# A change to a kernel

A Trainium2 kernel in raw Bass. Each change is traced through the code before it is run; then its result is given, and at the end why.

## The inputs

From the reference program:

~~~python
kernel_name = 'mk_conv_attn_hybrid_d2_conv_nchw512_r2_44bffa'
~~~

The reference program's inputs, by name, type and shape:

~~~text
x: float32 [4, 256, 32, 32]
L0_conv_wq: float32 [32, 256]
L0_conv_wk: float32 [32, 256]
L0_conv_wv: float32 [256, 256]
L0_conv_gamma: float32 [1]
L1_attn_gn_scale: float32 [256]
L1_attn_gn_bias: float32 [256]
L1_attn_w_qkv: float32 [256, 768]
L1_attn_b_qkv: float32 [768]
L1_attn_w_proj: float32 [256, 256]
L1_attn_b_proj: float32 [256]
L1_ffn_Wr: float32 [256, 8]
L1_ffn_br: float32 [8]
L1_ffn_W1: float32 [8, 256, 1024]
L1_ffn_b1: float32 [8, 1024]
L1_ffn_W2: float32 [8, 1024, 256]
L1_ffn_b2: float32 [8, 256]
~~~

## The kernel

This version passes the check below. Parts that the changes do not touch are left out, as marked.

~~~python
from contextlib import ExitStack
import numpy as np
import concourse.bass as bass
from concourse import mybir
F32 = mybir.dt.float32
F32R = mybir.dt.float32r
I32 = mybir.dt.int32
ALU = mybir.AluOpType
ACT = mybir.ActivationFunctionType
AX = mybir.AxisListType
P = 128
B, C, N = 4, 256, 1024
CT = C // P
NB = N // P
HALF = 512
D = 32
NH = C // D
HG = P // D
GROUPS = 32
E, H = 8, 1024
KC = H // P
TB = B * NB
TILES = TB + E - 1
REGION = TB * P + P
QUARTER = N // 4
# ... lines 26 to 28 left out
LN_EPS, GN_EPS = 1e-5, 1e-5
SCALE = float(1.0 / np.sqrt(D))
RSQRT_SEED = float(0x5F3759DF)
class Steps:
    def __init__(self, eng, sem, base=0):
        self.eng, self.sem, self.base, self.n = eng, sem, base, 0
    def did(self, ins):
        self.n += 1
        ins.then_inc(self.sem, 1)
    def wait(self):
        self.eng.wait_ge(self.sem, self.base + self.n)
# ... lines 40 to 43 left out
def rsqrt(nc, steps, out, v, tmp):
    steps.did(nc.vector.tensor_scalar(tmp.bitcast(I32), v.bitcast(I32), 1, None, ALU.logical_shift_right))
    steps.wait()
    steps.did(nc.vector.tensor_scalar(out.bitcast(I32), tmp.bitcast(I32), -1.0, RSQRT_SEED, ALU.mult, ALU.add))
    steps.wait()
    for _ in range(3):
        steps.did(nc.vector.tensor_tensor(tmp, out, out, ALU.mult))
        steps.wait()
        steps.did(nc.vector.scalar_tensor_tensor(tmp, tmp, -0.5, v, ALU.mult, ALU.mult))
        steps.wait()
        steps.did(nc.vector.scalar_tensor_tensor(out, tmp, 1.5, out, ALU.add, ALU.mult))
        steps.wait()
class Phase:
    def __init__(self, nc, ctx, tag):
        self.nc, self.ctx, self.tag = nc, ctx, tag
    def sb(self, name, shape, dt=F32):
        return self.ctx.enter_context(self.nc.sbuf_tensor(self.tag + name, shape, dt))
    def ps(self, name, shape):
        return self.ctx.enter_context(self.nc.psum_tensor(self.tag + name, shape, F32))
# ... lines 63 to 75 left out
def moments(nc, st, mv, bst, pause):
    st.wait()
    nc.vector.memset(pause[:, :], 0.0)
    for j in range(NB):
        st.did(nc.vector.bn_aggr(mv[:, j, :], bst[:, j, :]))
# ... lines 81 to 84 left out
def by_token(nc, dst, src, w, q):
    for j in range(4):
        for t in range(CT):
            last = nc.tensor.matmul(dst[:, j // 2, j % 2 * C:(j % 2 + 1) * C],
# ... lines 89 to 94 stand in the diff
STACK_DMAS = 7
class Heads:
    def __init__(self, nc, ctx, memory):
# ... lines 98 to 102 left out
        self.mrow = [self.sb(f"mrow_{x}", [NB, P], F32R) for x in ("hi", "lo")]
        self.v_stored = sems.sems("v_stored")
        self.stack_in = [sems.sems(f"stack_in{s}") for s in range(SLOTS)]
        self.maxrow_in = [sems.sems(f"maxrow_in{s}") for s in range(SLOTS)]
        self.pe_max, self.pe_maxt, self.a_mrow = sems.sems("pe_max", "pe_maxt", "a_mrow")
        self.v_max, self.v_mh, self.v_mrow = sems.sems("v_max", "v_mh", "v_mrow")
    def sb(self, name, shape, dt=F32):
        return self.memory.enter_context(self.nc.sbuf_tensor("s_" + name, shape, dt, side="right"))
# ... lines 111 to 114 left out
    def loaded(self, sem_of, per, t, j):
        return sem_of[j % SLOTS], (t + j // SLOTS + 1) * per
# ... lines 117 to 120 left out
        for st, parts in zip(self.stk[s], ((q_hi, q_lo, q_hi), (k_hi, k_hi, k_lo))):
# ... lines 122 to 125 left out
    def maxima(self, pe, ps_m, g, s, nb, first=False):
        n_st, m_st = self.stk[s]
        for half in range(2):
            if not first:
                pe.wait_ge(self.v_max, 2 * g + half - 1)
            self.nc.tensor.matmul(ps_m[:, half, :], n_st[0:STACK, nb * P:(nb + 1) * P],
                                  m_st[0:STACK, half * HALF:(half + 1) * HALF], start=True, stop=True).then_inc(self.pe_max, 1)
    def block_max(self, dve, ps_m, g, k, nb):
        for half in range(2):
            dve.wait_ge(self.pe_max, 2 * g + half + 1)
            self.nc.vector.tensor_reduce(self.nmax[k][:, nb, half:half + 1], ps_m[:, half, :], AX.X, ALU.max,
                                         negate=True).then_inc(self.v_max, 1)
    def least(self, dve, t, j, first=False):
        h, nm = SLOTS * t + j, self.nmax[j % 2]
        dve.wait_ge(self.v_max, 2 * NB * (h + 1))
        if not first:
            dve.wait_ge(self.pe_maxt, h)
        self.nc.vector.tensor_reduce(self.nmaxes[:, :], nm[:, :, :], AX.X, ALU.min).then_inc(self.v_mh, 1)
    def max_turn(self, pe, dst, ident, t, j):
        pe.wait_ge(self.v_mh, SLOTS * t + j + 1)
        self.nc.tensor.transpose(dst[0:NB, 0:P], self.nmaxes[:, :], ident[:, :]).then_inc(self.pe_maxt, 1)
    def row_hi(self, act, src, t, j, first=False):
        act.wait_ge(self.pe_maxt, SLOTS * t + j + 1)
        if not first:
            act.wait_ge(*self.loaded(self.maxrow_in, 32, t, j - 1))
        self.nc.scalar.activation(self.mrow[0][:, :], src[0:NB, 0:P], ACT.Copy).then_inc(self.a_mrow, 1)
    def row_lo(self, dve, src, t, j):
        dve.wait_ge(self.a_mrow, SLOTS * t + j + 1)
        self.nc.vector.tensor_tensor(self.mrow[1][:, :], src[0:NB, 0:P], raw(self.mrow[0][:, :]), ALU.subtract).then_inc(self.v_mrow, 1)
    def max_rows(self, sp, t, j):
        sp.wait_ge(self.v_mrow, SLOTS * t + j + 1)
        for part in range(2):
            sp.dma_start(raw(self.stk[j % SLOTS][0][STACK + part:STACK + part + 1, :]),
                         raw(self.mrow[part][:, :])).then_inc(self.maxrow_in[j % SLOTS], 16)
def conv_phase(nc, io, keep, hd):
# ... lines 161 to 174 stand in the diff
        expd = sb("expd", [P, NB, N])
        hi0, lo0 = sb("conv_hi", [2 * D, N], F32R), sb("conv_lo", [2 * D, N], F32R)
        hi = [sb(f"head_hi{s}", [P, N], F32R) for s in range(4)]
        lo = [sb(f"head_lo{s}", [P, N], F32R) for s in range(4)]
        nmax = [sb(f"nmax{k}", [P, NB, 2]) for k in range(2)]
# ... lines 180 to 186 stand in the diff
        gdev, gw, gab = sb("gdev", [P, CT]), sb("gw", [P, CT]), sb("gab", [P, 2, CT])
        ps_e = [ps(f"ps_e{k}", [P, 2, HALF]) for k in range(2)]
        ps_m = ps("ps_m", [P, 2, HALF])
        ps_v = ps("ps_v", [P, 2, HALF])
        turned_max, sums = ps_v[0:2 * NB, 0, 0:P], ps_m[:, 0, 0:CT]
        qk0_in, v0_in, xc_half_in = sem("qk0_in", "v0_in", "xc_half_in")
        consts_in, xc_in, stack_in, maxrow_in = sem("consts_in", "xc_in", "stack_in", "maxrow_in")
        xt_in = [sem(f"xt_in{k}") for k in range(2)]
        spilled, v_stored = sem("spilled"), hd.v_stored
        r_stored = [sem(f"r_stored{k}") for k in range(2)]
        pe_qk0, pe_v0, pe_max, pe_maxt = sem("pe_qk0", "pe_v0", "pe_max", "pe_maxt")
        pe_exp, pe_pv0, pe_lnt, pe_gn, pe_qk1, pe_v1 = sem("pe_exp", "pe_pv0", "pe_lnt", "pe_gn", "pe_qk1", "pe_v1")
        a_hi0, a_v0, a_mrow, a_exp, a_h, a_hi = sem("a_hi0", "a_v0", "a_mrow", "a_exp", "a_h", "a_hi")
        v_set, v_step, v_mh, v_lo0, v_max, v_split = sem("v_set", "v_step", "v_mh", "v_lo0", "v_max", "v_split")
# ... lines 201 to 208 stand in the diff
            (w_v1[:, :, :], io["w_v1"].rearrange("(t p) m -> p t m", p=P)),
            (b_qk1[:, :], io["b_qk1"]), (gnw[:, :, :], io["gnw"]),
            (b_v1[:, :], io["b_v1"].partition_broadcast(P)),
# ... lines 212 to 215 left out
        with nc.Block() as block:
            @block.sync
            def _(sp):
# ... lines 219 to 229 left out
                def max_rows(b):
                    sp.wait_ge(a_mrow, b + 1)
                    for part in range(2):
                        sp.dma_start(raw(stk[b % 2][0][STACK + part:STACK + part + 1, :]),
                                     raw(mrow[part * NB:(part + 1) * NB, :])).then_inc(maxrow_in, 16)
# ... lines 235 to 237 left out
                        image_in(b)
# ... lines 239 to 246 stand in the diff
                                         raw(s[it][:, :])).then_inc(spilled, 16)
                    if b + 2 < B:
                        max_rows(b + 2)
# ... lines 250 to 253 left out
                for half, arrived in enumerate((xc_half_in, xc_in)):
                    cols = slice(half * HALF, (half + 1) * HALF)
# ... lines 256 to 264 left out
                for b in range(B):
# ... lines 266 to 270 left out
                    if b:
                        heads_out(b - 1)
                    else:
                        max_rows(1)
# ... lines 275 to 284 stand in the diff
                    pool.dma_start(x_t[b % 2][:, :, :], io["x_t"][b].rearrange("(j p) c -> p j c", p=P)).then_inc(xt_in[b % 2], 16)
                pool.wait_ge(v0_in, 16)
# ... lines 287 to 293 stand in the diff
                    pool.wait_ge(g_res, 2 * b + 1)
                    nc.gpsimd.tensor_tensor(r[:, :, :], r[:, :, :], over_blocks(b_pr[:, :], NB), ALU.add).then_inc(g_res, 1)
                    pool.wait_ge(g_res, 2 * b + 2)
                    pool.dma_start(io["r_scr"][b].rearrange("(j p) c -> p j c", p=P), r[:, :, :]).then_inc(r_stored[b % 2], 16)
# ... lines 298 to 301 left out
            def _(act):
# ... lines 303 to 313 left out
                def max_rows(b):
                    act.wait_ge(pe_maxt, b + 1)
                    if b:
                        act.wait_ge(maxrow_in, 32 * b)
                    nc.scalar.activation(mrow[:, :], turned_max, ACT.Copy).then_inc(a_mrow, 1)
# ... lines 319 to 326 left out
                def heads_in(b):
                    act.wait_ge(v_gab, b + 1)
                    if b:
                        act.wait_ge(pe_v1, 2 * b)
                    for t in range(CT):
# ... lines 332 to 339 stand in the diff
                        nc.scalar.activation(hi[it][:, :], flat(ps_e[it % 2]), ACT.Identity,
                                             bias=b_qk1[:, it:it + 1]).then_inc(a_hi, 1)
# ... lines 342 to 345 left out
                for b in range(-1, B):
                    if b >= 1:
                        heads_in(b - 1)
                    if b + 1 < B:
                        max_rows(b + 1)
# ... lines 351 to 357 stand in the diff
                    if b == 0:
# ... lines 359 to 384 left out
                def maxima(b, nb):
                    n_st, m_st = stk[b % 2]
                    if nb == 0:
                        pe.wait_ge(stack_in, 96 * b + 96)
                    for half in range(2):
                        if b + nb:
                            pe.wait_ge(v_max, 2 * (b * NB + nb) + half - 1)
                        nc.tensor.matmul(ps_m[:, half, :], n_st[0:STACK, nb * P:(nb + 1) * P],
                                         m_st[0:STACK, half * HALF:(half + 1) * HALF], start=True, stop=True).then_inc(pe_max, 1)
                def max_turn(b):
                    pe.wait_ge(v_split, b + 1)
                    if b == 0:
                        pe.wait_ge(a_v0, PIECES)
                    else:
                        pe.wait_ge(v_res0, NB * b - 1)
                    nc.tensor.transpose(turned_max, raw(msplit[:, :]), ident[:, :]).then_inc(pe_maxt, 1)
# ... lines 401 to 414 left out
                def outputs(b, j):
# ... lines 416 to 418 left out
                    if j >= 2:
                        pe.wait_ge(v_res0, NB * b + j - 1)
# ... lines 421 to 429 stand in the diff
                        for t in range(CT):
                            turn(nc, ps_e[t], lambda j: lnt[:, j, t * P:(t + 1) * P], ident).then_inc(pe_lnt, 1)
# ... lines 432 to 439 stand in the diff
                def heads_qk(b, it):
                    pe.wait_ge(a_h, 2 * b + 2)
                    if it >= 2:
                        pe.wait_ge(v_lo, 4 * b + it - 1)
# ... lines 444 to 464 left out
                for b in range(-1, B):
                    for j in range(NB if b >= 0 else 0):
                        outputs(b, j)
                        if b:
                            for part, n in precedes.get(j, ()):
# ... lines 470 to 475 stand in the diff
                            for part, n in follows.get(j, ()):
# ... lines 477 to 479 left out
                    if b + 1 < B:
# ... lines 481 to 484 left out
                        for m in range(NB):
# ... lines 486 to 504 stand in the diff
                    nc.vector.memset(raw(hd.stk[s][1][STACK:ROWS, :]), 1.0)
# ... lines 506 to 513 left out
                def block_max(b, nb):
                    for half in range(2):
                        dve.wait_ge(pe_max, 2 * (b * NB + nb) + half + 1)
                        nc.vector.tensor_reduce(nmax[b % 2][:, nb, half:half + 1], ps_m[:, half, :], AX.X, ALU.max,
                                                negate=True).then_inc(v_max, 1)
# ... lines 519 to 542 left out
                def first_norm(b):
                    moments(nc, st, mv, bst, pause)
                    st.wait()
                    if b:
                        dve.wait_ge(g_res, 2 * b - 1)
                    layer_norm(nc, st, v_ln, lnt, res[b % 2], mv, var, rstd, tmp)
# ... lines 549 to 582 left out
                def heads_v(b, q):
                    dve.wait_ge(pe_v1, 2 * b + q + 1)
                    if b:
                        dve.wait_ge(v_stored, 16 * b)
                    nc.vector.tensor_tensor(vhead[:, :, 4 * q:4 * q + 4, :].rearrange("p h j d -> p j h d"),
                                            flat(ps_e[q]).rearrange("p (j h d) -> p j h d", h=NH, d=D),
                                            b_v1[:, :].rearrange("p (o h d) -> p o h d", o=1, d=D).to_broadcast([P, 4, NH, D]),
                                            ALU.add).then_inc(v_v1, 1)
# ... lines 591 to 596 stand in the diff
                split_max(0)
                dve.wait_ge(consts_in, all_consts)
# ... lines 599 to 607 stand in the diff
                                split_max(b + 1)
                        residual(b, j)
                        if b:
                            for part, n in follows.get(j, ()):
                                part(b - 1, n)
# ... lines 613 to 631 stand in the diff
        sb, ps, sem = ph.sb, ph.ps, ph.sems
        HEADS = B * NH
        ident, ones = keep["ident"], sb("ones", [P, D])
# ... lines 635 to 639 left out
        vals_t, vals_c, w_pr = keep["vals_t"], keep["vals_c"], keep["w_pr"]
        padding = keep["padding"]
        rc8 = [sb(f"rc8{k}", [P, 4, 2]) for k in range(2)]
        ps_m, ps_e = keep["ps_v0"], [keep["ps_v1"], ps("ps_e1", [P, 2, HALF])]
        ps_o = [ps(f"ps_o{k}", [P, HALF]) for k in range(2)]
        stack_in, maxrow_in = hd.stack_in, hd.maxrow_in
        ones_in = sem("ones_in")
# ... lines 647 to 652 stand in the diff
                  (keep["b_rt"][:, :], io["b_rt"].partition_broadcast(P)),
                  (keep["prior"][:, 0, :], io["region"])]
# ... lines 655 to 662 stand in the diff
                head(HEADS // SLOTS - 1, j, left=SLOTS - 1 - j)
        with nc.Block() as block:
# ... lines 665 to 671 stand in the diff
                    if not first:
                        if left >= SLOTS - 1:
                            sp.wait_ge(pe_exp, NB * h)
# ... lines 675 to 685 stand in the diff
                for name, _ in TABLE_CONSTS:
# ... lines 687 to 691 left out
            def _(pool):
# ... lines 693 to 695 left out
                nc.gpsimd.memset(padding[:, 0:C], 0.0).then_inc(g_zero, 1)
                pool.dma_start(padding[:, C:C + 1].bitcast(I32), io["pad_id"]).then_inc(pad_in, 16)
# ... lines 698 to 704 stand in the diff
                    for m in range(1, ADDED):
# ... lines 706 to 709 left out
                        else:
# ... lines 711 to 716 stand in the diff
                def outputs(t, j):
                    h = SLOTS * t + j
# ... lines 719 to 725 stand in the diff
                        if not first:
# ... lines 727 to 729 left out
                        nc.scalar.activation(expd[:, m, :], flat(ps_e[m % 2]), ACT.Exp, scale=SCALE).then_inc(a_exp, 1)
                        if m == 1 and left >= 1:
                            hd.row_hi(act, ps_o[j % 2], t, j + 1)
                        if m == 3 and not first:
# ... lines 734 to 739 stand in the diff
                stream(act, head)
                outputs(HEADS // SLOTS - 1, SLOTS - 1)
            @block.tensor
            def _(pe):
                nc.tensor.transpose(ps_o[1][:, 0:P], ident[:, :], ident[:, :]).then_inc(pe_ot, 1)
# ... lines 745 to 780 left out
                def project(q):
# ... lines 782 to 784 left out
                    by_token(nc, (ps_m, ps_e[0])[q], vals_c, w_pr, q).then_inc(sems["pe_pr"], 1)
# ... lines 786 to 792 stand in the diff
                            pe.wait_ge(*hd.loaded(maxrow_in, 32, t, j))
# ... lines 794 to 804 left out
                    for c in range(NB // 2):
# ... lines 806 to 809 left out
                        step_scores(2 * c + 1)
# ... lines 811 to 820 stand in the diff
                            if c == 1:
                                if first:
                                    pe.wait_ge(ones_in, 16)
                                if left >= 1:
                                    pe.wait_ge(hd.v_mrow, h + 2)
# ... lines 826 to 839 left out
            def _(dve):
                nc.vector.memset(rc8[0][:, :, :], 0.0).then_inc(v_norm, 1)
                def norm(t, j):
                    h = SLOTS * t + j
                    dve.wait_ge(pe_ot, h + 2)
                    dve.wait_ge(v_norm, h + 1)
# ... lines 846 to 848 left out
                    nc.vector.tensor_tensor(vals_t[:, bass.ds(t, 1), :, j * D:(j + 1) * D].rearrange("p o (q a) d -> p (o q) a d", a=2),
# ... lines 850 to 856 stand in the diff
                        if left >= ahead:
                            hd.block_max(dve, ps_m, NB * h + LEAD + i, (j + ahead) % 2, (i + LEAD) % NB)
                        if i == 1 and left >= 1:
                            hd.least(dve, t, j + 1)
                        if i == 2 and left >= 1:
# ... lines 862 to 867 stand in the diff
    sp.dma_start(keep[f"res{b}"][:, :, :], io["r_scr"][b].rearrange("(j p) c -> p j c", p=P)).then_inc(sems[f"res_in{b}"], 16)
# ... lines 869 to 878 left out
        sb, ps, sem = ph.sb, ph.ps, ph.sems
        ident, b_rt, w_pr, w_rt, vals_t, lnt = (keep[n] for n in ("ident", "b_rt", "w_pr", "w_rt", "vals_t", "lnt"))
        token_id, before, allones, expert_rev = (keep[n] for n in ("token_id", "before", "allones", "expert_rev"))
# ... lines 882 to 885 left out
        vals_c, l2_c, lg = keep["vals_c"], sb("l2_c", [P, CT, N]), sb("lg", [P, QUARTER])
        keep["res2"], keep["res3"] = sb("res2", [P, NB, C]), sb("res3", [P, NB, C])
        res = [keep[f"res{b}"] for b in range(B)]
        bst, mv = sb("bst", [P, NB, 6]), sb("mv", [P, NB, 2])
        pause = sb("pause", [P, 1])
        var, tmp = sb("var", [P, NB]), sb("tmp", [P, NB])
        rstd, shift = [sb(f"rstd{k}", [P, NB]) for k in range(2)], [sb(f"shift{k}", [P, NB]) for k in range(2)]
        ps_v = [keep[f"ps_v{k}"] for k in range(2)]
# ... lines 894 to 901 left out
        a_ln, a_l2t, a_rt = sem("a_ln", "a_l2t", "a_rt")
        v_step, v_res1, v_shift, v_rt = sem("v_step", "v_res1", "v_shift", "v_rt")
# ... lines 904 to 915 left out
                        sp.dma_start(keep["res0"][:, :, :], io["b2"].partition_broadcast(P)).then_inc(sems["bias_in"], 16)
# ... lines 917 to 932 left out
                def normed(b):
                    act.wait_ge(v_shift, b + 1)
                    for half in range(2):
                        for j in range(4 * half, 4 * half + 4):
                            last = nc.scalar.activation(lnt[:, b * NB + j, 0:C], res[b][:, j, :], ACT.Identity,
                                                        scale=rstd[b % 2][:, j:j + 1], bias=shift[b % 2][:, j:j + 1])
                        last.then_inc(a_ln, 1)
# ... lines 940 to 1022 left out
                def step(ins):
                    st.did(ins)
                    st.wait()
# ... lines 1026 to 1084 left out
def expert_phase(nc, io, keep, sems):
    with ExitStack() as ctx:
        def sb(name, shape, dt=F32):
            return ctx.enter_context(nc.sbuf_tensor(name, shape, dt))
        def ps(name, shape):
            return ctx.enter_context(nc.psum_tensor(name, shape, F32))
        def sem(name):
            return ctx.enter_context(nc.semaphore(name))
        w2, prior = keep["w2"], keep["prior"]
        ident = keep["ident"]
# ... lines 1095 to 1109 left out
        t_rows, pause = sb("t_rows", [P, C]), sb("pause", [P, 5])
# ... lines 1111 to 1217 left out
                def step(ins):
                    st.did(ins)
                    st.wait()
# ... lines 1221 to 1345 left out
def program(nc, io):
    for n, shape in (("qk_scr", [2, 2, B * NH, D, N]),
                     ("v_scr", [P, B * NH, NB * D]), ("r_scr", [B, N, C]), ("t_scr", [B * N + P, C]), ("xs_scr", [E * REGION, C + 1])):
        io[n] = nc.dram_tensor(n, shape, F32, kind="Internal").ap()
# ... lines 1350 to 1363 stand in the diff
        until_experts = ctx.enter_context(ExitStack())
        for k in range(2):
            keep[f"ps_v{k}"] = until_experts.enter_context(nc.psum_tensor(f"ps_v{k}", [P, 2, HALF], F32))
        keep["token_id"] = ctx.enter_context(nc.sbuf_tensor("token_id", [P, TB], I32))
# ... lines 1368 to 1370 left out
        keep["pos"] = ctx.enter_context(nc.sbuf_tensor("pos", [P, TB], I32))
# ... lines 1372 to 1383 left out
    part = _np.arange(P)
# ... lines 1385 to 1407 left out
    feed, io = {}, {}
# ... lines 1409 to 1411 left out
        io[name] = nc.dram_tensor(f"in_{name}", a.shape, _mybir.dt.from_np(a.dtype), kind="ExternalInput").ap()
# ... lines 1413 to 1417 left out
~~~

## The check

Each version is built for the chip and then run in the instruction-level simulator with its race detector on. The run must end, and the outputs must be finite and agree with the reference within bounds. A version can fail by a data race, a semaphore race, a deadlock, NaN or inf, wrong values, a read of memory that it has not written, or a refusal by the build. The simulator fills memory that was never written with NaN and refuses most reads of bytes that still belong to an earlier tile.

## Change 1, to the kernel above

~~~diff
--- before.py
+++ after.py
@@ -89,6 +89,15 @@
                                     src[:, t, (4 * q + j) * P:(4 * q + j + 1) * P], w[:, t, :],
                                     start=(t == 0), stop=(t == CT - 1))
     return last
+class Lent:
+    def __init__(self, w2):
+        self.image = [w2[:, e, :, :] for e in range(E)]
+        rows = [im.rearrange("p k c -> p (k c)") for im in self.image]
+        self.x_c, self.h_c = (rows[e].rearrange("p (t n) -> p t n", t=CT) for e in (3, 6))
+        self.res, self.x_t, self.lnt = [self.image[0], self.image[4]], self.image[1:3], self.image[5]
+        self.w_qk1 = rows[7][:, 0:CT * 4 * P].rearrange("p (t g m) -> p t g m", t=CT, g=4)
+        self.w_v1 = rows[7][:, CT * 4 * P:CT * (4 * P + C)].rearrange("p (t m) -> p t m", t=CT)
+        self.b_v1, self.b_pr = rows[7][:, 6 * C:7 * C], rows[7][:, 7 * C:8 * C]
 SLOTS = HG
 LEAD = 2 * NB - 2
 EARLY = 2
@@ -161,14 +170,11 @@
     with ExitStack() as ctx:
         ph = Phase(nc, ctx, "a_")
         sb, ps, sem = ph.sb, ph.ps, ph.sems
-        ident, gmat = keep["ident"], sb("gmat", [P, P])
-        w_qk0, w_v0 = sb("w_qk0", [P, CT, 2 * D]), sb("w_v0", [P, CT, C])
-        w_qk1, w_v1 = sb("w_qk1", [P, CT, 4, P]), sb("w_v1", [P, CT, C])
-        b_qk1, gnw = sb("b_qk1", [P, 4]), sb("gnw", [P, CT, 2])
-        b_v1, b_pr, gamma = sb("b_v1", [P, C]), sb("b_pr", [P, C]), sb("gamma", [P, 1])
-        x_c, x_t = sb("x_c", [P, CT, N]), [sb(f"x_t{k}", [P, NB, C]) for k in range(2)]
-        res, lnt = [sb(f"res{k}", [P, NB, C]) for k in range(2)], sb("lnt", [P, NB, C])
-        h_c = sb("h_c", [P, CT, N])
+        ident, gmat, b_qk1, gnw, bst = (keep[n] for n in ("ident", "gmat", "b_qk1", "gnw", "bst"))
+        lent = Lent(keep["w2"])
+        w_qk0, w_v0, gamma = sb("w_qk0", [P, CT, 2 * D]), sb("w_v0", [P, CT, C]), sb("gamma", [P, 1])
+        w_qk1, w_v1, b_v1, b_pr = lent.w_qk1, lent.w_v1, lent.b_v1, lent.b_pr
+        x_c, x_t, res, lnt, h_c = lent.x_c, lent.x_t, lent.res, lent.lnt, lent.h_c
         vhead = keep["res0"][:, :, :].rearrange("p j c -> p (j c)").rearrange("p (h j d) -> p h j d", h=NH, j=NB)
         val = [sb(f"val{k}", [P, NB, C + 1]) for k in range(2)]
         stk = [[sb(f"stk{k}{x}", [ROWS, N], F32R) for x in "nm"] for k in range(2)]
@@ -180,7 +186,7 @@
         nmaxes, msplit = sb("nmaxes", [P, NB]), sb("msplit", [P, 2 * NB], F32R)
         mrow = sb("mrow", [2 * NB, P], F32R)
         rc, rg = sb("rc", [P, 1]), sb("rg", [P, 1])
-        bst, mv, gst = sb("bst", [P, NB, 6]), sb("mv", [P, NB, 2]), sb("gst", [P, CT, 2, 6])
+        mv, gst = sb("mv", [P, NB, 2]), sb("gst", [P, CT, 2, 6])
         pause = sb("pause", [P, 1])
         var, rstd, tmp = sb("var", [P, NB]), sb("rstd", [P, NB]), sb("tmp", [P, NB])
         mvc, mg = sb("mvc", [P, CT, 2]), sb("mg", [P, CT])
@@ -201,8 +207,9 @@
         v_res0, v_ln, v_gst, v_gd1, v_gdev, v_gab = sem("v_res0", "v_ln", "v_gst", "v_gd1", "v_gdev", "v_gab")
         v_lo, v_v1, v_sums, g_res = sem("v_lo", "v_v1", "v_sums", "g_res")
         PIECES = 4
-        HEAD_BLOCKS = (2, 2, 2, 2, 2, 1, 1, 1, 1)
-        assert sum(HEAD_BLOCKS) == LEAD
+        assert LEAD == 2 * NB - 2
+        def lead(j, amid):
+            return 2 * j - 1 if amid else 2 * j
         consts = [
             (ident[:, :], io["ident"]), (gmat[:, :], io["gmat"]),
             (w_qk1[:, :, :, :], io["w_qk1"].rearrange("(t p) g m -> p t g m", p=P)),
@@ -239,8 +246,6 @@
                 def heads_out(b):
                     for it in range(4):
                         g, k = it // 2, it % 2
-                        if b == B - 1 and it == 3:
-                            hd.max_rows(sp, 0, 0)
                         sp.wait_ge(v_lo, 4 * b + it + 1)
                         for part, s in enumerate((hi, lo)):
                             sp.dma_start(io["qk_scr"][k, part, b * NH + g * HG:b * NH + (g + 1) * HG].rearrange("h d n -> (h d) n"),
@@ -275,10 +280,10 @@
                     if b + 2 < B:
                         stacks(b + 2)
                         next_image(b + 3)
-                heads_out(B - 1)
+                hd.max_rows(sp, 0, 0)
                 for k in range(2):
-                    sp.wait_ge(r_stored[k], 16 * B // 2)
-                sp.wait_ge(spilled, 16 * 8 * B)
+                    sp.wait_ge(r_stored[k], 16 * ((B - k) // 2))
+                sp.wait_ge(spilled, 16 * 8 * (B - 1))
             @block.gpsimd
             def _(pool):
                 def image_in(b):
@@ -287,7 +292,7 @@
                 image_in(0)
                 image_in(1)
                 pool.wait_ge(consts_in, all_consts)
-                for b in range(B):
+                for b in range(B - 1):
                     r = res[b % 2]
                     pool.wait_ge(v_ln, b + 1)
                     nc.gpsimd.tensor_tensor(r[:, :, :], r[:, :, :], lnt[:, :, :], ALU.add).then_inc(g_res, 1)
@@ -332,8 +337,6 @@
                         nc.scalar.activation(h_c[:, t, :], flat(ps_e[t]), ACT.Identity,
                                              scale=gab[:, 0, t:t + 1], bias=gab[:, 1, t:t + 1]).then_inc(a_h, 1)
                     for it in range(4):
-                        if b == B - 1 and it == 3:
-                            hd.row_hi(act, ps_v[:, 0, :], 0, 0, first=True)
                         act.wait_ge(pe_qk1, 4 * b + it + 1)
                         if b:
                             act.wait_ge(spilled, 128 * b)
@@ -351,7 +354,7 @@
                         if b + 2 < B:
                             project(b + 2)
                         exponentials(b + 1, after=(b + 2 < B))
-                heads_in(B - 1)
+                hd.row_hi(act, ps_v[:, 0, :], 0, 0, first=True)
             @block.tensor
             def _(pe):
                 def project(b):
@@ -421,9 +424,17 @@
                     elif b == B - 1:
                         pe.wait_ge(v_res0, NB * b + j - 1)
                     for m in range(NB):
+                        if b == B - 1 and j and m == NB // 2:
+                            head_maxima(lead(j, True))
                         last = nc.tensor.matmul(ps_v[:, j % 2, 0:C + 1], expd[:, m, j * P:(j + 1) * P],
                                                 val[b % 2][:, m, :], start=(m == 0), stop=(m == NB - 1))
                     last.then_inc(pe_pv0, 1)
+                def head_maxima(g):
+                    if g % NB == 0:
+                        pe.wait_ge(*hd.loaded(hd.stack_in, 16 * STACK_DMAS, 0, g // NB))
+                    if g == 0:
+                        pe.wait_ge(v_max, 2 * NB * B)
+                    hd.maxima(pe, ps_m, g, g // NB, g % NB, first=(g == 0))
                 def norms(b, part):
                     if part == 0:
                         pe.wait_ge(v_ln, b + 1)
@@ -432,8 +443,8 @@
                     else:
                         if b + 2 < B:
                             pe.wait_ge(v_max, 2 * (NB * (b + 2) + part + 1))
-                        elif b == B - 1:
-                            pe.wait_ge(hd.v_max, 2 * sum(HEAD_BLOCKS[:part]))
+                        elif b == B - 2:
+                            pe.wait_ge(hd.v_max, 2 * (lead(part + 1, True) + 1))
                         pe.wait_ge(*((v_gst, 2 * b + 2), (v_gdev, b + 1))[part - 1])
                         nc.tensor.matmul(sums, gmat[:, :], (mvc[:, :, 0], gw[:, :])[part - 1], start=True, stop=True).then_inc(pe_gn, 1)
                         pe.wait_ge(v_sums, 2 * b + part)
@@ -470,6 +481,11 @@
                                 part(b - 1, n)
                         if b + 1 < B and not (b and j == NB - 1):
                             maxima(b + 1, j)
+                        if b == B - 1 and j < NB - 1:
+                            head_maxima(lead(j, False))
+                        if b == B - 1 and j == NB - 1:
+                            pe.wait_ge(v_res0, NB * B - 1)
+                            hd.max_turn(pe, ps_v[:, 0, :], ident, 0, 0)
                         if b and b + 1 < B and j == NB - 1:
                             max_turn(b + 1)
                         if b:
@@ -486,19 +502,6 @@
                             scores(b + 1, m)
                             if 1 <= m <= PIECES and b + 2 < B:
                                 values_piece(b + 2, m - 1)
-                last_image = [(norms, n) for n in range(3)] + [(heads_qk, n) for n in range(4)] + [(heads_v, n) for n in range(2)]
-                for i, (part, n) in enumerate(last_image):
-                    part(B - 1, n)
-                    first = sum(HEAD_BLOCKS[:i])
-                    for g in range(first, first + HEAD_BLOCKS[i]):
-                        if g % NB == 0:
-                            pe.wait_ge(*hd.loaded(hd.stack_in, 16 * STACK_DMAS, 0, g // NB))
-                        if g == 0:
-                            pe.wait_ge(v_max, 2 * NB * B)
-                        hd.maxima(pe, ps_m, g, g // NB, g % NB, first=(g == 0))
-                    if (part, n) == (heads_qk, 2):
-                        pe.wait_ge(v_res0, NB * B)
-                        hd.max_turn(pe, ps_v[:, 0, :], ident, 0, 0)
             @block.vector
             def _(dve):
                 for s in range(EARLY):
@@ -591,6 +594,10 @@
                 precedes = {2: [(norms, 1)], 3: [(norms, 2)]}
                 follows = {0: [(norms, 0)], 5: [(heads_qk, 0), (heads_qk, 1)], 6: [(heads_qk, 2), (heads_qk, 3)],
                            7: [(heads_v, 0), (heads_v, 1)]}
+                def head_block_max(g):
+                    hd.block_max(dve, ps_m, g, g // NB, g % NB)
+                    if g == NB - 1:
+                        hd.least(dve, 0, 0, first=True)
                 project(0)
                 for nb in range(NB):
                     block_max(0, nb)
@@ -599,9 +606,13 @@
                 project(1)
                 for b in range(B):
                     for j in range(NB):
+                        if b == B - 1 and j:
+                            head_block_max(lead(j, True))
                         if b:
                             for part, n in precedes.get(j, ()):
                                 part(b - 1, n)
+                        if b == B - 1 and j < NB - 1:
+                            head_block_max(lead(j, False))
                         if b + 1 < B and not (b and j == NB - 1):
                             block_max(b + 1, j)
                             if j == NB - 1:
@@ -613,19 +624,15 @@
                             if b + 1 < B and j == NB - 2:
                                 block_max(b + 1, NB - 1)
                                 split_max(b + 1)
-                    first_norm(b)
+                    if b < B - 1:
+                        first_norm(b)
                     if b + 2 < B:
                         project(b + 2)
-                last_image = [(norms, n) for n in range(3)] + [(heads_qk, n) for n in range(4)] + [(heads_v, n) for n in range(2)]
-                for i, (part, n) in enumerate(last_image):
-                    part(B - 1, n)
-                    first = sum(HEAD_BLOCKS[:i])
-                    for g in range(first, first + HEAD_BLOCKS[i]):
-                        hd.block_max(dve, ps_m, g, g // NB, g % NB)
-                        if g == NB - 1:
-                            hd.least(dve, 0, 0, first=True)
-                    if (part, n) == (heads_qk, 2):
-                        hd.row_lo(dve, ps_v[:, 0, :], 0, 0)
+                hd.row_lo(dve, ps_v[:, 0, :], 0, 0)
+PART_ROUNDS = 5
+NORM_STEPS = {(1, 0): 0, (1, 2): 1, (1, 4): 2, (1, 5): 3, (1, 6): 4, (1, 7): 5, (2, 0): 6, (2, 2): 7}
+TURNS, SUMS, QK, V1 = range(2, 6), range(6, 8), range(8, 16), range(16, 20)
+SCALE_HEAD, SPILL_HEADS, ROWS_HEADS = 8, range(10, 18, 2), range(3, 11)
 def head_phase(nc, io, keep, sems, hd):
     with ExitStack() as ctx:
         ph = Phase(nc, ctx, "h_")
@@ -647,6 +654,18 @@
         pe_exp, pe_pv, pe_sum, pe_ot = sem("pe_exp", "pe_pv", "pe_sum", "pe_ot")
         a_exp, a_o, g_add = sem("a_exp", "a_o", "g_add")
         v_rc, v_norm = sem("v_rc", "v_norm")
+        lent = Lent(keep["w2"])
+        last_res, last_lnt, last_h = lent.res[(B - 1) % 2], lent.lnt, lent.h_c
+        gmat, b_qk1, gnw, bst = (keep[n] for n in ("gmat", "b_qk1", "gnw", "bst"))
+        hi, lo = (vals_c[:, i, :] for i in range(2))
+        vhead = keep["res0"][:, :, :].rearrange("p j c -> p (j c)").rearrange("p (h j d) -> p h j d", h=NH, j=NB)
+        mv, gst, pause = sb("mv", [P, NB, 2]), sb("gst", [P, CT, 2, 6]), sb("pause", [P, 1])
+        var, rstd, tmp, shift = (sb(n, [P, NB]) for n in ("var", "rstd", "tmp", "shift"))
+        mvc, mg, gdev, gw = sb("mvc", [P, CT, 2]), sb("mg", [P, CT]), sb("gdev", [P, CT]), sb("gw", [P, CT])
+        gab = sb("gab", [P, 2, CT])
+        pe_part, v_part, a_part, a_ln, a_h = sem("pe_part", "v_part", "a_part", "a_ln", "a_h")
+        v_pstep, v_shift, v_gst, v_gw, v_gab = sem("v_pstep", "v_shift", "v_gst", "v_gw", "v_gab")
+        g_rows, rows_stored, part_spilled = sem("g_rows", "rows_stored", "part_spilled")
         g_set, g_zero, pad_in = sem("g_set", "g_zero", "pad_in")
         consts = [(keep["w_pr"][:, :, :], io["w_pr"].rearrange("(t p) m -> p t m", p=P)),
                   (keep["w_rt"][:, :, :], io["w_rt"].rearrange("(t p) m -> p t m", p=P)),
@@ -655,8 +674,11 @@
         consts += [(keep[n][:, :], io[n]) for n in ("token_id", "before", "allones", "expert_rev")]
         assert len(consts) == OUTPUT_CONSTS
         def stream(eng, head):
-            head(0, 0, first=True)
-            with eng.Fori(0, HEADS // SLOTS - 1) as t:
+            head(0, 0, first=True, part=True)
+            for t in range(PART_ROUNDS):
+                for j in range(1, SLOTS + 1):
+                    head(t, j, part=True)
+            with eng.Fori(PART_ROUNDS, HEADS // SLOTS - 1) as t:
                 for j in range(1, SLOTS + 1):
                     head(t, j)
             for j in range(1, SLOTS):
@@ -665,7 +687,7 @@
             @block.sync
             def _(sp):
                 sp.dma_start(ones[:, :], io["allones"][:, 0:D]).then_inc(ones_in, 16)
-                def head(t, j, first=False, left=SLOTS):
+                def head(t, j, first=False, left=SLOTS, part=False):
                     h = SLOTS * t + j
                     if left >= 1:
                         hd.max_rows(sp, t, j + 1)
@@ -675,11 +697,29 @@
                             sp.wait_ge(pe_pv, NB * h)
                             hd.load(sp, io, t, j + SLOTS - 1)
                         if j == 2:
+                            if part and h == 18:
+                                sp.wait_ge(rows_stored, 16)
                             sp.dma_start(keep["w2"][:, bass.ds(t, 1)].rearrange("p o k m -> p (o k m)"),
                                          io["w2"][bass.ds(t, 1)].rearrange("o p m -> (o p) m")).then_inc(sems["w_in"], 16)
+                    if part and h in SPILL_HEADS:
+                        it = SPILL_HEADS.index(h)
+                        sp.wait_ge(v_part, h - 2)
+                        g, k = it // 2, it % 2
+                        for x, rows in enumerate((hi, lo)):
+                            sp.dma_start(io["qk_scr"][k, x, (B - 1) * NH + g * HG:(B - 1) * NH + (g + 1) * HG].rearrange("h d n -> (h d) n"),
+                                         rows).then_inc(part_spilled, 16)
+                    if part and h == ROWS_HEADS[-1] + 1:
+                        sp.wait_ge(g_rows, 2 * NB)
+                        sp.dma_start(io["r_scr"][B - 1].rearrange("(j p) c -> p j c", p=P), last_res).then_inc(rows_stored, 16)
+                    if part and h == V1[-1] + 1:
+                        sp.wait_ge(v_part, h - 2)
+                        sp.dma_start(io["v_scr"][:, (B - 1) * NH:B * NH].rearrange("p h x -> p (h x)"),
+                                     vhead[:, :, :, :].rearrange("p h j d -> p (h j d)")).then_inc(hd.v_stored, 16)
+                        sp.wait_ge(hd.v_stored, 16 * B)
+                        sp.wait_ge(part_spilled, 16 * 8)
                 for j in range(EARLY, SLOTS):
                     hd.load(sp, io, 0, j)
-                sp.wait_ge(hd.v_stored, 16 * B)
+                sp.wait_ge(hd.v_stored, 16 * (B - 1))
                 stream(sp, head)
                 for dst, src in consts:
                     sp.dma_start(dst, src).then_inc(sems["consts_in"], 16)
@@ -698,7 +738,7 @@
                 pool.wait_ge(g_zero, 1)
                 pool.wait_ge(pad_in, 16)
                 pool.dma_start(io["t_scr"][B * N:B * N + P, :], padding[:, 0:C]).then_inc(sems["zeroed"], 16)
-                def head(t, j, first=False, left=SLOTS):
+                def head(t, j, first=False, left=SLOTS, part=False):
                     if not left:
                         return
                     h, total = SLOTS * t + j, added[j % 2]
@@ -711,6 +751,13 @@
                             pool.wait_ge(g_add, (ADDED - 1) * h + m - 1)
                         nc.gpsimd.tensor_tensor(total[:, :], (expd[:, 0, :] if m == 1 else total[:, :]), expd[:, m, :],
                                                 ALU.add).then_inc(g_add, 1)
+                    if part and h in ROWS_HEADS:
+                        i = ROWS_HEADS.index(h)
+                        row = last_res[:, i, :]
+                        pool.wait_ge(a_ln, i + 1)
+                        nc.gpsimd.tensor_tensor(row, row, last_lnt[:, i, :], ALU.add).then_inc(g_rows, 1)
+                        pool.wait_ge(g_rows, 2 * i + 1)
+                        nc.gpsimd.tensor_tensor(row, row, lent.b_pr, ALU.add).then_inc(g_rows, 1)
                 stream(pool, head)
             @block.scalar
             def _(act):
@@ -719,7 +766,7 @@
                     act.wait_ge(pe_sum, h + 2)
                     act.wait_ge(pe_ot, h + 1)
                     nc.scalar.activation(osum[:, :], ps_o[j % 2][:, :], ACT.Copy).then_inc(a_o, 1)
-                def head(t, j, first=False, left=SLOTS):
+                def head(t, j, first=False, left=SLOTS, part=False):
                     h = SLOTS * t + j
                     for m in range(NB):
                         act.wait_ge(pe_exp, NB * h + m + 1)
@@ -734,6 +781,34 @@
                             outputs(t, j - 1)
                         if m in (4, NB - 1) and not left:
                             values_in(m // 5)
+                        if part and (h, m) in NORM_STEPS:
+                            normed(NORM_STEPS[h, m])
+                        if part and h == SCALE_HEAD and m in (4, 6):
+                            scaled(m // 2 - 2)
+                    if part and h in TURNS:
+                        turned_in(h, ps_o[(j + 1) % 2])
+                    if part and h in QK:
+                        high(h, ps_o[(j + 1) % 2])
+                def normed(i):
+                    act.wait_ge(v_shift, 1)
+                    nc.scalar.activation(last_lnt[:, i, :], last_res[:, i, :], ACT.Identity,
+                                         scale=rstd[:, i:i + 1], bias=shift[:, i:i + 1]).then_inc(a_ln, 1)
+                def turned_in(h, bank):
+                    n = TURNS.index(h)
+                    act.wait_ge(pe_part, h - 1)
+                    nc.scalar.activation(last_h[:, n % CT, n // CT * HALF:(n // CT + 1) * HALF], bank[:, :], ACT.Copy).then_inc(a_part, 1)
+                def scaled(i):
+                    act.wait_ge(v_gab, 1)
+                    act.wait_ge(a_part, len(TURNS))
+                    nc.scalar.activation(last_h[:, i, :], last_h[:, i, :], ACT.Identity,
+                                         scale=gab[:, 0, i:i + 1], bias=gab[:, 1, i:i + 1]).then_inc(a_h, 1)
+                def high(h, bank):
+                    it, half = QK.index(h) // 2, QK.index(h) % 2
+                    act.wait_ge(pe_part, h - 1)
+                    if it and half == 0:
+                        act.wait_ge(part_spilled, 32 * it)
+                    nc.scalar.activation(hi[:, half * HALF:(half + 1) * HALF].bitcast(F32R), bank[:, :], ACT.Identity,
+                                         bias=b_qk1[:, it:it + 1]).then_inc(a_part, 1)
                 def values_in(i):
                     act.wait_ge(sems["pe_vt"], i + 1)
                     nc.scalar.activation(vals_c[:, i, :], flat(ps_m), ACT.Copy).then_inc(sems["a_vt"], 1)
@@ -786,7 +861,31 @@
                 def all_sums(t, j):
                     pe.wait_ge(g_add, (ADDED - 1) * (SLOTS * t + j + 1))
                     sums(j, added[j % 2], pe_sum, last=True)
-                def head(t, j, first=False, left=SLOTS):
+                def last_image(h, bank):
+                    pe.wait_ge(v_norm, h + 1)
+                    if h in TURNS:
+                        n = TURNS.index(h)
+                        i, half = n % CT, n // CT
+                        pe.wait_ge(a_ln, 4 * half + 4)
+                        for k in range(4):
+                            mm = nc.tensor.transpose(bank[:, k * P:(k + 1) * P], last_lnt[:, 4 * half + k, i * P:(i + 1) * P], ident[:, :])
+                    elif h in SUMS:
+                        pe.wait_ge(*((v_gst, CT), (v_gw, 1))[SUMS.index(h)])
+                        mm = nc.tensor.matmul(bank[:, 0:CT], gmat[:, :], (mvc[:, :, 0], gw[:, :])[SUMS.index(h)], start=True, stop=True)
+                    elif h in QK:
+                        it, half = QK.index(h) // 2, QK.index(h) % 2
+                        pe.wait_ge(a_h, CT)
+                        for i in range(CT):
+                            mm = nc.tensor.matmul(bank[:, :], lent.w_qk1[:, i, it, :], last_h[:, i, half * HALF:(half + 1) * HALF],
+                                                  start=(i == 0), stop=(i == CT - 1))
+                    else:
+                        for k in range(2):
+                            nb = 2 * V1.index(h) + k
+                            for i in range(CT):
+                                mm = nc.tensor.matmul(bank[:, k * C:(k + 1) * C], last_h[:, i, nb * P:(nb + 1) * P], lent.w_v1[:, i, :],
+                                                      start=(i == 0), stop=(i == CT - 1))
+                    mm.then_inc(pe_part, 1)
+                def head(t, j, first=False, left=SLOTS, part=False):
                     h = SLOTS * t + j
                     def step_scores(i):
                         if i == 0:
@@ -811,10 +910,16 @@
                         step_maxima(2 * c + 1)
                         if c == 2 and not first:
                             outputs(t, j - 1)
+                        if c == 3 and part and TURNS[0] <= h <= V1[-1]:
+                            last_image(h, ps_o[(j + 1) % 2])
                         if c == 0:
                             if not first:
                                 tail(j - 1)
                                 pe.wait_ge(v_norm, h)
+                            if part and h - 1 in TURNS:
+                                pe.wait_ge(a_part, TURNS.index(h - 1) + 1)
+                            if part and TURNS[0] < h <= V1[-1] + 1:
+                                pe.wait_ge(v_part, h - 2)
                             if left >= 1:
                                 hd.max_turn(pe, ps_o[j % 2], ident, t, j + 1)
                         else:
@@ -850,7 +955,7 @@
                                             turned[:, 0, :, :, :],
                                             rc8[j % 2][:, :, :].rearrange("p q (a o) -> p q a o", o=1).to_broadcast([P, 4, 2, D]),
                                             ALU.mult).then_inc(v_norm, 1)
-                def head(t, j, first=False, left=SLOTS):
+                def head(t, j, first=False, left=SLOTS, part=False):
                     h = SLOTS * t + j
                     for i in range(NB):
                         ahead = 1 if i < 2 else 2
@@ -862,6 +967,59 @@
                             hd.row_lo(dve, ps_o[j % 2], t, j + 1)
                         if i == 5 and not first:
                             norm(t, j - 1)
+                        if first and i == 3:
+                            moments(nc, st, mv, bst, pause)
+                        if first and i == 6:
+                            last_scale()
+                        if part and i == 0 and TURNS[0] < h <= V1[-1] + 1:
+                            last_image(h - 1, ps_o[j % 2])
+                st = Steps(dve, v_pstep)
+                def step(ins):
+                    st.did(ins)
+                    st.wait()
+                def last_scale():
+                    st.wait()
+                    step(nc.vector.tensor_scalar(var[:, :], mv[:, :, 1], LN_EPS, None, ALU.add))
+                    rsqrt(nc, st, rstd[:, :], var[:, :], tmp[:, :])
+                    nc.vector.scalar_tensor_tensor(shift[:, :], mv[:, :, 0], -1.0, rstd[:, :], ALU.mult, ALU.mult).then_inc(v_shift, 1)
+                def last_image(h, bank):
+                    if h in QK:
+                        it, half = QK.index(h) // 2, QK.index(h) % 2
+                        cols = slice(half * HALF, (half + 1) * HALF)
+                        dve.wait_ge(a_part, len(TURNS) + QK.index(h) + 1)
+                        nc.vector.scalar_tensor_tensor(lo[:, cols], bank[:, :], b_qk1[:, it:it + 1], hi[:, cols],
+                                                       ALU.add, ALU.subtract).then_inc(v_part, 1)
+                        return
+                    dve.wait_ge(pe_part, h - 1)
+                    if h in TURNS:
+                        n = TURNS.index(h)
+                        nc.vector.bn_stats(gst[:, n % CT, n // CT, :], bank[:, :]).then_inc(v_part, 1)
+                        if h == TURNS[-1]:
+                            dve.wait_ge(v_part, h - 1)
+                            nc.vector.memset(pause[:, :], 0.0)
+                            for i in range(CT):
+                                nc.vector.bn_aggr(mvc[:, i, :], gst[:, i, :, :].rearrange("p a s -> p (a s)")).then_inc(v_gst, 1)
+                            dve.wait_ge(v_gst, CT)
+                    elif h == SUMS[0]:
+                        nc.vector.tensor_copy(mg[:, :], bank[:, 0:CT]).then_inc(v_part, 1)
+                        dve.wait_ge(v_part, h - 1)
+                        step(nc.vector.tensor_tensor(gdev[:, :], mvc[:, :, 0], mg[:, :], ALU.subtract))
+                        step(nc.vector.tensor_tensor(gdev[:, :], gdev[:, :], gdev[:, :], ALU.mult))
+                        nc.vector.tensor_tensor(gw[:, :], gdev[:, :], mvc[:, :, 1], ALU.add).then_inc(v_gw, 1)
+                    elif h == SUMS[1]:
+                        nc.vector.tensor_scalar(var[:, 0:CT], bank[:, 0:CT], GN_EPS, None, ALU.add).then_inc(v_part, 1)
+                        dve.wait_ge(v_part, h - 1)
+                        dve.wait_ge(a_ln, NB)
+                        rsqrt(nc, st, rstd[:, 0:CT], var[:, 0:CT], tmp[:, 0:CT])
+                        step(nc.vector.tensor_tensor(gab[:, 0, :], rstd[:, 0:CT], gnw[:, :, 0], ALU.mult))
+                        step(nc.vector.tensor_tensor(tmp[:, 0:CT], gab[:, 0, :], mg[:, :], ALU.mult))
+                        nc.vector.tensor_tensor(gab[:, 1, :], gnw[:, :, 1], tmp[:, 0:CT], ALU.subtract).then_inc(v_gab, 1)
+                    else:
+                        j = 2 * V1.index(h)
+                        nc.vector.tensor_tensor(vhead[:, :, j:j + 2, :].rearrange("p h j d -> p j h d"),
+                                                bank[:, :].rearrange("p (j h d) -> p j h d", h=NH, d=D),
+                                                lent.b_v1.rearrange("p (o h d) -> p o h d", o=1, d=D).to_broadcast([P, 2, NH, D]),
+                                                ALU.add).then_inc(v_part, 1)
                 stream(dve, head)
                 norm(HEADS // SLOTS - 1, SLOTS - 1)
 def res_load(sp, io, keep, sems, b):
@@ -1350,14 +1508,15 @@
     with ExitStack() as ctx:
         def kept(names):
             return {n: ctx.enter_context(nc.sbuf_tensor(n, shape, F32)) for n, shape in names}
-        keep = kept((("ident", [P, P]), ("res0", [P, NB, C])))
+        keep = kept((("ident", [P, P]), ("res0", [P, NB, C]), ("w2", [P, E, KC, C]), ("gmat", [P, P]), ("b_qk1", [P, 4]),
+                     ("gnw", [P, CT, 2]), ("bst", [P, NB, 6])))
         during_heads = ctx.enter_context(ExitStack())
         heads = Heads(nc, ctx, during_heads)
         conv_phase(nc, io, keep, heads)
         sems = {n: ctx.enter_context(nc.semaphore(n)) for n in (
             "zeroed", "w_in", "scattered", "last_scattered", "v_pos", "consts_in",
             "pe_vt", "pe_pr", "a_vt", "res_in0", "res_in1", "res_in2", "res_in3", "table_in", "bias_in")}
-        keep.update(kept((("w2", [P, E, KC, C]), ("padding", [P, C + 1]), ("vals_t", [P, B * CT, NB, P]),
+        keep.update(kept((("padding", [P, C + 1]), ("vals_t", [P, B * CT, NB, P]),
                           ("res1", [P, NB, C]), ("w_pr", [P, CT, C]), ("w_rt", [P, CT, D]), ("b_rt", [P, E]),
                           ("prior", [P, TB + 1, E]), ("b1_t", [P, E, KC]), ("before", [P, P]), ("allones", [P, P]),
                           ("expert_rev", [P, E]), ("vals_c", [P, CT, N])) + TABLE_CONSTS))
~~~

### Trace

1. Hunks in order.
- `Lent`: views of `w2` [P,8,8,256]. Images 0 and 4 are `res`, 1 and 2 `x_t`, 3 `x_c`, 5 `lnt`, 6 `h_c`, 7 the weights and biases.
- Conv buffers move to `Lent`. `gmat`, `b_qk1`, `gnw`, `bst` move to `keep`.
- `lead` replaces `HEAD_BLOCKS`.
- Conv SP, pool, ACT: image 3's tail is dropped, `max_rows` and `row_hi` move to the end, final counts change.
- Conv PE, DVE: head maxima (`ps_m`, `hd.v_max`) run inside image 3's loop, `max_turn` writes `ps_v` bank 0.
- Head phase: new small tiles, 13 semaphores, five unrolled rounds.
- Head SP: spills, the `r_scr` and `v_scr` stores, the `rows_stored` wait.
- Head pool, ACT, PE, DVE: image 3's tail through `ps_o[(j+1)%2]`, counted by `pe_part`, `a_part`, `v_part`.
- `program`: `w2` is allocated before the conv phase.

2. Views and space. An image is 8·256 = 2048 floats, which equals [NB,C] and [CT,N]. Image 7 holds `w_qk1` 0:1024, `w_v1` 1024:1536, `b_v1` 1536:1792, `b_pr` 1792:2048, with no overlap. `w2` adds 64 KiB to the conv phase. The removed tiles are 8+16+16+8+8+4+2+1+1 = 64 KiB, so the net change is zero.

3. `lead`. j=0 gives block 0, j=1 gives 1 and 2, j=6 gives 11 and 12, j=7 gives 13. That is 14 blocks, equal to LEAD. PE and DVE use the same order. `sums` shares `ps_m` bank 0. At j=2, `norms(2,1)` waits `hd.v_max` 2·(3+1) = 8, so blocks 0 to 3 are reduced, and DVE issues `head_block_max(3)` before its own `precedes`. At j=3 the wait is 12 with blocks 0 to 5 issued. `pe.wait_ge(v_sums, ...)` holds block 4 back until the sums are read. The place of the first `hd.load` on conv SP is left out.

4. Conv `max_turn`. It waits `v_res0` 31, so residual (3,6), the last reader of `ps_v` bank 0, is done; j=7 uses bank 1. `v_mh` 1 comes from `least` at g=7. `row_hi`, `row_lo` and `max_rows` chain on `pe_maxt`, `a_mrow` and `v_mrow`. Final counts: `r_stored[0]` 32 (b=0,2), `r_stored[1]` 16 (b=1), `spilled` 384, `v_stored` 48. The first three match three images; the conv `v_scr` store is left out.

5. Does a `w2` load overwrite a live view? `w2[t]` loads at h = 4t+2. Images 0 to 3 are not used in the head phase. Image 4 is `last_res`, loaded at h=18 behind `sp.wait_ge(rows_stored, 16)`; that store at h=11 waited `g_rows` 16, which follows `a_ln` 8. Images 5, 6, 7 load at h = 22, 26, 30. At h=20 SP waits `v_part` 18, which follows `pe_part` 18, the last PE read of `last_h` and `w_v1`, and is itself the last read of `b_v1`. Pool reads of `lnt` and `b_pr` ended at `g_rows` 16. Every load is covered.

6. Counters. PE runs `last_image` for h = 2..19, so `pe_part` is h−1 after head h. DVE runs `last_image(h-1)` in heads 3..20 with one `v_part` each. The spill at h=10 waits `v_part` 8, which covers QK heads 8 and 9; h=16 waits 14, covering 14 and 15. `high` waits `part_spilled` 32·it before rewriting `hi`. The `lo` write follows through `a_part`, and the next pair of spills cannot issue before that wait passes, so the count is unambiguous. Head 24's stack loads at h=21, after the waits at h=20 for 64 and 128.

7. Norm chain. `normed` waits `v_shift` 1 and reaches `a_ln` 8 at (2,2). Transposes at h=2,3 need 4, at h=4,5 need 8. `rstd` is rewritten behind `dve.wait_ge(a_ln, NB)`. `v_gst` 2 rises in DVE head 6 and `v_gw` in head 7, each at i=0, ahead of PE's c=3 in the same head. `v_gab` rises in DVE head 8. `scaled(1)` at m=6 needs scores 6, which PE issues at c=3 before it waits `a_h` 2. No cycle appears.

8. Writes to the borrowed bank. `last_image` on PE waits `v_norm` h+1: the memset gives 1 and `norm(h-1)` brings h+1, so the previous head's DVE norm is done; the lines that say which bank it reads are left out. The next head's `max_turn` into the same bank waits `a_part` (TURNS) and `v_part` h−2. In V1 the two groups run one after the other, so the second `start` clears bits of a finished group only. Writers are ordered against the new readers.

9. Readers of the borrowed bank against each other. In QK, DVE waits `a_part` 4+index+1, after ACT. In SUMS and V1 only DVE reads. In TURNS two engines read all 128 partitions of the whole bank:
- ACT `turned_in`: `act.wait_ge(pe_part, h - 1)`, then a Copy of `bank[:, :]`.
- DVE: `dve.wait_ge(pe_part, h - 1)`, then `bn_stats(..., bank[:, :])`.
Take h=2, bank `ps_o[1]`. ACT reads it after exp m=7 of head 2. DVE reads `ps_o[3 % 2]` at i=0 of head 3. Is there an indirect order? DVE's other wait at i=0 is `pe_max` in `block_max`, raised by PE's first maxima of head 3. PE's `pe.wait_ge(a_part, ...)` stands under `if c == 0`, after `step_maxima(2 * c + 1)`, so it comes too late to order that read. An unseen wait on `a_exp` in `step_scores` cannot help either: ACT issues `turned_in` after the last exp of head 2. In the other direction ACT never waits on `v_part`. The same holds for h = 3, 4, 5. The Trainium skill, page "PSUM — Partial Sum Buffer", states that two engines on one bank and quadrant at once collide, a ScalarE read against a VectorE read included, and that the guard must be by bank. Both reads fall at the turn from head h to h+1, so they can also overlap in time.

10. Operands. Pool touches SBUF only. Each new DVE instruction has at most one PSUM tensor input. `hi` is written as F32R and read as F32 over the same bytes; `lo` stays F32 and reaches the stacks through DRAM. `bst` for image 3 is kept and is read first by `moments` in head 0; its writer `residual` is left out. `gst` is filled in all four (n%2, n//2) cells before `bn_aggr`, behind `v_part` 4.

11. Weighing. Counts, lent views and writer order all close on printed lines. The one open fault is step 9: no semaphore orders the ACT and DVE reads of `ps_o[(j+1)%2]` in heads 2 to 5, first met on `ps_o[1]` between heads 2 and 3. The Trainium skill does not say whether the race detector reports two reads, so a pass remains possible. The forecast is a PSUM bank conflict.

Verdict before the run: it fails with a data race (chance of passing: 38 in 100).

### Result

The version failed with a data race.

~~~text
PsumBankConflict: PSUM bank conflict (core 0): DVE READ(h_ps_o1) and the earlier Activation READ(h_ps_o1) both use PSUM bank 7, partitions 0-31, and nothing orders them: the earlier instruction is Activation instruction #113 and engine DVE is only synchronized with Activation instructions through #110.
Prior Instruction I-3276 : ACT Activation wait:S[h_pe_part]>=1 out=[dt.float32@w2_set+12288:[[16384, 128], [1, 512]]] in=[dt.float32@h_ps_o1_set:[[512, 128], [1, 512]], 0, 1, 0] func=ActivationFunctionType.Copy  update:S[h_a_part]++1
Current Instruction I-8079 : DVE BNStats wait:S[h_pe_part]>=1 out=[dt.float32@h_gst_set:[[24, 128], [1, 6]]] in=[dt.float32@h_ps_o1_set:[[512, 128], [1, 512]]]  update:S[h_v_part]++1
~~~

## Trying a fix

Step 9 already names this fault: at h=2 ACT instruction #113, `turned_in` writing `last_h` (`w2` offset 12288), and DVE's `bn_stats` into `gst` both wait only `h_pe_part` 1 before reading `ps_o[1]`; DVE knows ACT through #110. The repair must order these reads in all four `TURNS`.

~~~diff
--- before.py
+++ after.py
@@ -994,4 +994,5 @@
                     if h in TURNS:
                         n = TURNS.index(h)
+                        dve.wait_ge(a_part, n + 1)
                         nc.vector.bn_stats(gst[:, n % CT, n // CT, :], bank[:, :]).then_inc(v_part, 1)
                         if h == TURNS[-1]:
~~~

The n-th `turned_in` raises `a_part` to n+1, so each `bn_stats` follows the ACT read of its bank, for heads 2 to 5. ACT reaches that copy without anything from DVE's next head, and QK already uses the same wait, so a cycle is unlikely. No count or space changes. The remaining risk is a fault in later image-3 steps, which the first error may have hidden, or in left-out lines. Chance of passing: 77 in 100.

The patched version passed the check.

The run confirms that one wait clears the bank conflict and that no other fault stops this check; the patched version was not run on a chip. The patch cures the fault: in all four `TURNS` heads `bn_stats` now follows the ScalarE copy. It gives up the overlap of those two reads and keeps the rest of the change. The diff shows no other place with the same slip.

## Why change 1 failed

The deciding rule comes from the Trainium skill, page "PSUM — Partial Sum Buffer": two engines may not use one bank and quadrant at once, a read against a read included. The head phase already kept it on these banks: `row_lo` waits on `a_mrow`, which `row_hi` raises. The new `QK` branch keeps it too; `TURNS` did not.

A chip would be harmed whenever the reads overlap (not run): that page reports `PSUM_COLLISION`, status 1004, and wrong read data.

The trace in hindsight. Step 9 decided it, and its order of waits holds: PE's `a_part` wait comes too late to help DVE. The result settles the doubt in step 11, since the race detector does report a read against a read on one bank. The patched version differs by one wait and passes, so this check met no second fault in what steps 2 to 8 and 10 cover. Steps 3, 4, 8 and 10 rested in part on left-out lines: the first `hd.load`, the conv `v_scr` store, the bank that `norm` reads, and `residual`. Step 9's remark on `step_scores` also concerned unseen lines; the message agrees with it.

To carry over. When a change lets two engines use the same quadrant of one PSUM bank, even if both only read it, as a ScalarE copy and a VectorE `bn_stats` do here, check that one is ordered after the other's completion, by its own wait or through another engine. A shared wait on the producing matmul orders each after the writer but not against each other.
